# A change to a kernel

A Trainium2 kernel in raw Bass. Each change is traced through the code before it is run; then its result is given, and at the end why.

## The inputs

From the reference program:

~~~python
kernel_name = 'mk_decoder_preln_d4_seqx_r8_e7a077'
~~~

The reference program's inputs, by name, type and shape:

~~~text
x: float32 [8, 256, 128]
ctx_1024: float32 [8, 256, 128]
mask_Bx1xSxS2_ff0: float32 [8, 1, 256, 256]
L0_attn_w_attn: float32 [384, 128]
L0_attn_b_attn: float32 [384]
L0_attn_la_attn: float32 [32, 128]
L0_attn_lb_attn: float32 [384, 32]
L0_attn_w_proj: float32 [128, 128]
L0_attn_b_proj: float32 [128]
L0_attn_la_proj: float32 [32, 128]
L0_attn_lb_proj: float32 [128, 32]
L0_xattn_Wq: float32 [128, 128]
L0_xattn_bq: float32 [128]
L0_xattn_Wk: float32 [128, 128]
L0_xattn_bk: float32 [128]
L0_xattn_Wv: float32 [128, 128]
L0_xattn_bv: float32 [128]
L0_xattn_Wo: float32 [128, 128]
L0_xattn_bo: float32 [128]
L0_ffn_w_gate: int32 [384, 128]
L0_ffn_w_up: int32 [384, 128]
L0_ffn_w_down: int32 [128, 384]
L1_attn_Wq: float32 [128, 128]
L1_attn_Wk: float32 [128, 128]
L1_attn_Wv: float32 [128, 128]
L1_attn_Wo: float32 [128, 128]
L1_xattn_Wgq: float32 [64, 128]
L1_xattn_bgq: float32 [64]
L1_xattn_Wgk: float32 [64, 128]
L1_xattn_bgk: float32 [64]
L1_xattn_w_gate: float32 []
L1_xattn_b_gate: float32 []
L1_xattn_Wh: float32 [128, 128]
L1_xattn_bh: float32 [128]
L1_ffn_gate_w: float32 [8, 128]
L1_ffn_w1: float32 [8, 128, 512]
L1_ffn_w2: float32 [8, 512, 128]
L2_attn_Wq: float32 [128, 128]
L2_attn_Wk: float32 [128, 128]
L2_attn_Wv: float32 [128, 128]
L2_attn_Wo: float32 [128, 128]
L2_xattn_Wq: float32 [128, 128]
L2_xattn_Wk: float32 [128, 128]
L2_xattn_Wv: float32 [128, 128]
L2_ffn_gate_w: float32 [16, 128]
L2_ffn_w1: float32 [16, 128, 256]
L2_ffn_w2: float32 [16, 256, 128]
L3_xattn_wo_w: float32 [128, 128]
L3_xattn_wo_b: float32 [128]
L3_ffn_router_w: float32 [8, 128]
L3_ffn_expert_gate: float32 [8, 128, 256]
L3_ffn_expert_up: float32 [8, 128, 256]
L3_ffn_expert_down: float32 [8, 256, 128]
L3_ffn_shared_gate: float32 [128, 256]
L3_ffn_shared_up: float32 [128, 256]
L3_ffn_shared_down: float32 [256, 128]
~~~

## The kernel

This version passes the check below. Parts that the changes do not touch are left out, as marked.

~~~python
from contextlib import ExitStack
import numpy as np
import concourse.bass as bass
from concourse import mybir
F32 = mybir.dt.float32
BF16 = mybir.dt.bfloat16
I32 = mybir.dt.int32
ALU = mybir.AluOpType
ACT = mybir.ActivationFunctionType
AX = mybir.AxisListType
P = 128
B, S, D = 8, 256, 128
TPB = S // P
NT = B * TPB
H, HD = 16, 8
VW = HD + 1
BIG = -1.0e30
# ... lines 18 to 20 left out
        self.sem, self.n = sem, n
    def credit(self, eng):
        eng.sem_inc(self.sem, self.n)
    def now(self, b, k):
        return b * self.n + (self.n + k)
    def before(self, b, k):
        return b * self.n + k
class Chain:
    def __init__(self, eng, count):
        self.eng, self.count, self.k, self.b = eng, count, 0, 0
    def batch(self, b):
        self.b, self.k = b, 0
    def step(self, ins):
        ins.then_inc(self.count.sem, 1)
        self.k += 1
        self.eng.wait_ge(self.count.sem, self.count.now(self.b, self.k))
    def done(self):
        assert self.k == self.count.n, (self.k, self.count.n)
# ... lines 39 to 50 left out
class Mem:
    def __init__(self, nc, ctx):
        def sb(name, shape, dt=F32):
            return ctx.enter_context(nc.sbuf_tensor(name, shape, dt))
# ... lines 55 to 66 left out
        self.bias = sb("bias_rows", [1, 16, P])
        self.settled = ctx.enter_context(nc.semaphore("settled"))
    def settle(self, eng):
        eng.sem_inc(self.settled, 1)
def layernorm_scales(nc, mem, name, sem):
    with nc.Block() as block:
        @block.scalar
        def _(act):
            act.preload_act_table_set("natural_log_exp_and_others")
            nc.scalar.activation(mem.lnv[:], mem.mv[:, :, 1], ACT.Ln, bias=mem.eps[:]).then_inc(sem, 1)
            act.wait_ge(sem, 1)
            nc.scalar.activation(mem.rstd[:], mem.lnv[:], ACT.Exp, scale=-0.5).then_inc(sem, 1)
# ... lines 79 to 85 left out
def take_stats(nc, mem, dve, chain, b):
    for t in range(TPB):
        chain.step(nc.vector.bn_stats(mem.stats[:, t, :], mem.x[:, bass.ds(b * TPB + t, 1), :]))
        mem.settle(dve)
        chain.step(nc.vector.bn_aggr(mem.agg[:, t, :], mem.stats[:, t, :]))
        mem.settle(dve)
# ... lines 92 to 102 left out
def load_and_turn(nc, mem, w, dram):
    with ExitStack() as ctx:
        sems = ctx.enter_context(Semaphores(nc))
        def sb(name, shape, dt=F32):
            return ctx.enter_context(nc.sbuf_tensor(name, shape, dt))
# ... lines 108 to 141 left out
        def square(n):
            return dram[n]
        firsts = [(mem.x[:], dram["x"].rearrange("b (t p) d -> p (b t) d", p=P))]
        loads = [
            (w_attn[:], dram["L0_attn_w_attn"].rearrange("(j p) d -> p j d", p=P)),
            (lb_attn[:], dram["L0_attn_lb_attn"].rearrange("(j p) r -> p j r", p=P)),
            (lb_proj[:], dram["L0_attn_lb_proj"]), (la_attn[:], dram["L0_attn_la_attn"]),
            (la_proj[:], dram["L0_attn_la_proj"]),
            (mem.ctx[:], dram["ctx_1024"].rearrange("b (t p) d -> p (b t) d", p=P)),
            (ffn_int[:, 0, :], dram["L0_ffn_w_down"]),
            (ffn_int[:, 1, :].rearrange("p (j d) -> p j d", d=P), dram["L0_ffn_w_gate"].rearrange("(j p) d -> p j d", p=P)),
            (ffn_int[:, 2, :].rearrange("p (j d) -> p j d", d=P), dram["L0_ffn_w_up"].rearrange("(j p) d -> p j d", p=P)),
            (wgq[:], dram["L1_xattn_Wgq"]), (wgk[:], dram["L1_xattn_Wgk"]),
            (w["bgq"][:], dram["L1_xattn_bgq"].rearrange("(p a) -> p a", a=1)),
            (w["bgk"][:], dram["L1_xattn_bgk"].rearrange("(p a) -> p a", a=1)),
            (w["rope"][:], dram["rope"]),
            (w["w_gate"][:], dram["L1_xattn_w_gate"].rearrange("(p a) -> p a", a=1).to_broadcast([P, 1])),
            (w["b_gate"][:], dram["L1_xattn_b_gate"].rearrange("(p a) -> p a", a=1).to_broadcast([P, 1])),
        ]
        loads += [(nat[n][:], dram[n]) for n in SQUARE]
        loads += [(w[n][:], dram[n]) for n in DIRECT]
        loads += [(gate_nat[n][:], dram[n]) for n in gates]
        loads += [(mem.bias[0:1, k:k + dram[n].shape[0] // P, :],
                   dram[n].rearrange("(a j p) -> a j p", a=1, p=P)) for n, k in BIASES.items()]
# ... lines 166 to 173 stand in the diff
            @block.sync
            def _(sp):
                for dst, src in firsts:
                    sp.dma_start(dst, src).then_inc(first, 16)
                for dst, src in loads:
                    sp.dma_start(dst, src).then_inc(loaded, 16)
                for dst, src in late:
                    sp.dma_start(dst, src).then_inc(w["late"], 16)
            @block.gpsimd
            def _(pool):
                steps = Chain(pool, Count(built, 0))
                for dst in (mem.ident, mem.identb):
                    steps.step(nc.gpsimd.memset(dst[:], 0.0))
                    steps.step(nc.gpsimd.affine_select(out=dst[:], in_=dst[:], compare_op=ALU.not_equal, fill=1.0,
                                                       base=0, pattern=[[-1, P]], channel_multiplier=1))
                steps.step(nc.gpsimd.memset(w["causal"][:], 0.0))
                steps.step(nc.gpsimd.affine_select(out=w["causal"][:], in_=w["causal"][:], compare_op=ALU.is_ge,
                                                   fill=BIG, base=0, pattern=[[-1, P]], channel_multiplier=1))
                steps.step(nc.gpsimd.memset(w["strict"][:], 0.0))
                steps.step(nc.gpsimd.affine_select(out=w["strict"][:], in_=w["strict"][:], compare_op=ALU.is_gt,
                                                   fill=BIG, base=0, pattern=[[1, P]], channel_multiplier=-1))
                steps.step(nc.gpsimd.iota(w["offset"][:], pattern=[[1, P]], base=P, channel_multiplier=-1))
# ... lines 196 to 202 left out
                steps.step(nc.gpsimd.affine_select(out=tri[half:P, 1, 3 * half:S], in_=tri[half:P, 1, 3 * half:S],
                                                   compare_op=ALU.is_ge, fill=BIG, base=0, pattern=[[-1, half]],
                                                   channel_multiplier=1))
                for dst in (w["sel"][:],):
                    steps.step(nc.gpsimd.memset(dst, 0.0))
                    for off in (0, 32):
                        steps.step(nc.gpsimd.affine_select(out=dst, in_=dst, compare_op=ALU.not_equal, fill=1.0,
                                                           base=-off, pattern=[[-1, H], [0, P]], channel_multiplier=1))
                steps.step(nc.gpsimd.memset(w["rows"][:], 1.0))
                steps.step(nc.gpsimd.affine_select(out=w["rows"][:], in_=w["rows"][:], compare_op=ALU.is_ge, fill=0.0, base=0,
                                                   pattern=[[-HD, H]], channel_multiplier=1))
                steps.step(nc.gpsimd.affine_select(out=w["rows"][:], in_=w["rows"][:], compare_op=ALU.is_ge, fill=0.0,
                                                   base=HD - 1, pattern=[[HD, H]], channel_multiplier=-1))
                steps.step(nc.gpsimd.memset(w["neg_ones"][:], -1.0))
                steps.step(nc.gpsimd.memset(w["neg_tri"][:], -1.0))
                steps.step(nc.gpsimd.affine_select(out=w["neg_tri"][:], in_=w["neg_tri"][:], compare_op=ALU.is_ge,
                                                   fill=0.0, base=0, pattern=[[-1, P]], channel_multiplier=1))
                steps.step(nc.gpsimd.memset(w["ones"][:], 1.0))
                steps.step(nc.gpsimd.memset(w["earlier"][:], 1.0))
                steps.step(nc.gpsimd.affine_select(out=w["earlier"][:], in_=w["earlier"][:], compare_op=ALU.is_gt,
                                                   fill=0.0, base=0, pattern=[[1, P]], channel_multiplier=-1))
                steps.step(nc.gpsimd.memset(mem.ones_row[:], 1.0))
                steps.step(nc.gpsimd.memset(mem.eps[:], EPS))
                steps.step(nc.gpsimd.iota(w["desc_int"][:], pattern=[[-1, 16]], base=16, channel_multiplier=0))
# ... lines 227 to 251 left out
            def _(dve):
# ... lines 253 to 266 left out
                dve.wait_ge(moved_act, len(turns) // 2)
                dve.wait_ge(moved_dve, len(turns) // 2)
                for dst, src in ((w["L0_attn_w_attn"][:], lora[:, 0:3 * P]), (w["L0_attn_w_proj"][:], lora[:, 3 * P:4 * P])):
                    steps.step(nc.vector.scalar_tensor_tensor(dst, src, LORA_SCALE, dst, ALU.mult, ALU.add))
                for n in ("L2_attn_Wq", "L2_attn_Wk"):
                    a = w[n][:].rearrange("p (h d) -> p h d", d=HD)
                    r = w[n + "_rot"][:].rearrange("p (h d) -> p h d", d=HD)
                    steps.step(nc.vector.tensor_scalar(r[:, :, 0:HD // 2], a[:, :, HD // 2:HD], -1.0, None, ALU.mult))
                    steps.step(nc.vector.tensor_copy(r[:, :, HD // 2:HD], a[:, :, 0:HD // 2]))
                dve.wait_ge(built, w["built"])
                steps.step(nc.vector.tensor_copy(w["desc"][:], w["desc_int"][:]))
                steps.step(nc.vector.tensor_scalar(w["w_gate"][:], w["w_gate"][:], 0.5, None, ALU.mult))
                steps.step(nc.vector.tensor_scalar(w["b_gate"][:], w["b_gate"][:], 0.5, None, ALU.mult))
                dve.wait_ge(built, w["built"])
                steps.step(nc.vector.tensor_scalar(w["offset"][:], w["offset"][:], 3, None, ALU.bitwise_and))
# ... lines 282 to 287 stand in the diff
            (w["L3_ffn_up"][:, 8, :], dram["L3_ffn_shared_up"]),
            (w["L3_ffn_down"][:, 0:8, :, :], dram["L3_ffn_expert_down"].rearrange("e (c f) d -> f e c d", f=P)),
            (w["L3_ffn_down"][:, 8, :, :], dram["L3_ffn_shared_down"].rearrange("(c f) d -> f c d", f=P)),
    ]
    with nc.Block() as block:
        @block.sync
        def _(sp):
            for dst, src in loads:
                sp.dma_start(dst, src).then_inc(w["late"], 16)
    w["late_count"] += 16 * len(loads)
def multi_head(nc, mem, w, name, *, wq=None, wq_rot=None, wk=None, wk_rot=None, wv=None, wo, bq=None, bk=None, bv=None,
               bo=None, cross=False, lower=True, mask=None, dram_mask=None, scale=1.0, stick=False, relu=False):
    KEYS = (P, S) if lower else (S, S)
    FIRST = (0, P) if lower else (0, 0)
# ... lines 302 to 307 stand in the diff
        def sb(n, shape, dt=F32):
            return ctx.enter_context(nc.sbuf_tensor(f"{name}_{n}", shape, dt))
        def ps(n):
            return ctx.enter_context(nc.psum_tensor(f"{name}_{n}", [P, 512], F32))
        def count(n, k=1):
            return Count(sems(f"{name}_{n}"), k)
        h, hT = sb("h", [P, TPB, D]), sb("hT", [P, S])
        cT = sb("cT", [P, S]) if cross else hT
        qT = sb("qT", [P, S]) if wq is not None else hT
        kTm, kT = sb("kTm", [P, H, S]), sb("kT", [P, S])
        turned = sb("roped", [P, 4, S]) if rope else None
        v = sb("v", [P, TPB, H, VW])
        mx = sb("mx", [P, TPB, H])
        nm = w["nm"]
        probs = sb("probs", [P, RING, 2 * S])
        rec, y, yT = sb("rec", [P, TPB, H, 1]), sb("y", [P, TPB, D]), sb("yT", [P, S])
# ... lines 324 to 330 stand in the diff
        pair = psT[:, 0:S], psT[:, S:2 * S]
        scales = sems(f"{name}_scales")
        ones_set = sems(f"{name}_v_ones")
        s_h, s_hturned, s_hT, s_cT = count("h_ready"), count("h_turned"), count("hT_ready"), count("cT_ready")
        s_proj, s_q, s_k, s_v = count("projected"), count("q_ready"), count("k_ready", H), count("v_ready")
        s_score, s_max = count("scores_done", H), count("max_done", H)
        s_mturned, s_nm = count("max_turned"), count("neg_max_ready")
        s_logit, s_prob, s_pv = count("logits_done", H), count("probs_ready", H), count("pv_done", H)
# ... lines 339 to 346 stand in the diff
            if dram_mask is not None:
                @block.sync
                def _(sp):
                    s_mask.credit(sp)
                    with sp.Fori(0, B) as b:
                        sp.wait_ge(s_logit.sem, s_logit.before(b, H))
                        sp.dma_start(mrow[:], dram_mask[bass.ds(b, 1), 0, :, :].rearrange("a (t p) k -> p (a t) k", p=P)
                                     ).then_inc(s_mask.sem, 16)
            @block.gpsimd
            def _(pool):
                nc.gpsimd.memset(v[:], 1.0).then_inc(ones_set, 1)
                if cross:
                    s_cT.credit(pool)
                    with pool.Fori(0, B) as b:
                        if wk is not None:
                            pool.wait_ge(s_proj.sem, s_proj.before(b, 1))
                        else:
                            pool.wait_ge(s_k.sem, s_k.before(b, H))
                        mem.settle(pool)
                        nc.gpsimd.tensor_copy(cT[:], mem.ctxT[:, bass.ds(b * S, S)]).then_inc(s_cT.sem, 1)
# ... lines 367 to 379 stand in the diff
                    c.credit(pe)
                def project(dst, lhsT, rhs, bias):
                    last = nc.tensor.matmul(dst, lhsT, rhs, start=True, stop=bias is None)
                    if bias is not None:
                        last = nc.tensor.matmul(dst, bias[0], bias[1], start=False, stop=True)
                    return last
                def column_bias(k):
                    return None if k is None else (mem.bias[0:1, k, :], mem.ones_row[0:1, :])
                def row_bias(k):
                    return None if k is None else (mem.ones_row[0:1, 0:P], mem.bias[0:1, k, :])
                def score(g):
                    for t in range(TPB):
                        at = bank[g % RING][:, t * S:t * S + KEYS[t]]
                        masked = mask is not None or dram_mask is not None
# ... lines 394 to 397 left out
                        elif masked:
                            for j, (src, k0, k1) in enumerate(mask[t]):
                                last = nc.tensor.matmul(bank[g % RING][:, t * S + k0:t * S + k1], mem.identb[:], src,
                                                        start=False, stop=j == len(mask[t]) - 1, skip_group_check=True)
                    return last
                def logits(g):
                    for t in range(TPB):
                        n = S - FIRST[t]
                        at = bank[g % RING][:, AT[t]:AT[t] + n]
# ... lines 407 to 414 left out
                        for j, (m, one, u) in enumerate(parts):
                            q0 = AT[t] + u * P - FIRST[t]
                            last = nc.tensor.matmul(bank[g % RING][:, q0:q0 + P], m, one[:], start=False,
                                                    stop=j == len(parts) - 1, skip_group_check=True)
                    return last
                def remains(g):
                    for t in range(TPB):
                        n = S - FIRST[t]
                        at = bank[g % RING][:, AT[t]:AT[t] + n]
                        nc.tensor.matmul(at, kTm[:, g, t * P:(t + 1) * P], qT[:, FIRST[t]:S],
                                         start=True, stop=False, skip_group_check=True)
                        last = nc.tensor.matmul(at, w["neg_tri"][:], soft[:, g, AT[t]:AT[t] + n], start=False, stop=False, skip_group_check=True)
                        if t == 0:
                            nc.tensor.matmul(bank[g % RING][:, P:S], w["neg_ones"][:], soft[:, g, AT[1]:AT[1] + P],
                                             start=False, stop=False, skip_group_check=True)
                        last = nc.tensor.matmul(bank[g % RING][:, AT[t]:AT[t] + P], mem.identb[:], w["strict"][:], start=False,
                                                stop=True, skip_group_check=True)
                    return last
                def weigh(g):
                    for u in range(TPB):
                        tiles = [t for t in range(TPB) if FIRST[t] <= u * P]
                        for j, t in enumerate(tiles):
                            q0 = AT[t] + u * P - FIRST[t]
                            last = nc.tensor.matmul(O[:, u, g, :], probs[:, g % RING, q0:q0 + P], v[:, t, g, :],
                                                    start=j == 0, stop=j == len(tiles) - 1)
                    return last
                with pe.Fori(0, B) as b:
# ... lines 442 to 444 left out
                    mem.settle(pe)
# ... lines 446 to 448 left out
                    if wq is not None:
# ... lines 450 to 455 left out
                        mem.settle(pe)
# ... lines 457 to 470 left out
                    if not stick:
                        for g in range(H):
                            pe.wait_ge(s_max.sem, s_max.now(b, g - RING + 1))
                            pe.wait_ge(s_k.sem, s_k.now(b, g + 1))
                            score(g).then_inc(s_score.sem, 1)
                        pe.wait_ge(s_max.sem, s_max.now(b, H))
                        pe.wait_ge(s_hT.sem, s_hT.now(b, 1))
                        mem.settle(pe)
                        for t in range(TPB):
                            last = nc.tensor.transpose(psT[0:H, t * P:(t + 1) * P], mx[:, t, :], mem.ident[:])
                        last.then_inc(s_mturned.sem, 1)
                        pe.wait_ge(s_nm.sem, s_nm.now(b, 1))
                    else:
                        for g in range(H):
# ... lines 485 to 495 stand in the diff
                            pe.wait_ge(s_prob.sem, s_prob.now(b, g - RING + 1))
                            logits(g).then_inc(s_logit.sem, 1)
                        if g >= LAG:
                            pe.wait_ge(s_prob.sem, s_prob.now(b, g - LAG + 1))
                            mem.settle(pe)
                            weigh(g - LAG).then_inc(s_pv.sem, 1)
                    pe.wait_ge(s_y.sem, s_y.now(b, 1))
                    mem.settle(pe)
                    for t in range(TPB):
                        last = nc.tensor.transpose(psT[:, S + t * P:S + (t + 1) * P], y[:, t, :], mem.ident[:])
                    last.then_inc(s_yturned.sem, 1)
                    pe.wait_ge(s_yT.sem, s_yT.now(b, 1))
                    if wq is None:
                        pe.wait_ge(s_x.sem, s_x.before(b, 1))
                        mem.settle(pe)
                    mem.settle(pe)
                    for t in range(TPB):
                        last = project(psK[:, t * P:(t + 1) * P], yT[:, t * P:(t + 1) * P], wo, row_bias(bo))
                    last.then_inc(s_out.sem, 1)
            @block.scalar
# ... lines 516 to 521 stand in the diff
                        act.wait_ge(s_proj.sem, s_proj.before(b, 1))
                    else:
                        act.wait_ge(s_logit.sem, s_logit.before(b, H))
                    nc.scalar.copy(hT[:], pair[0]).then_inc(s_hT.sem, 1)
                    if wq is not None and not rope:
                        act.wait_ge(s_proj.sem, s_proj.now(b, 1))
                        act.wait_ge(s_logit.sem, s_logit.before(b, H))
                        if stick:
# ... lines 530 to 539 stand in the diff
                        act.wait_ge(s_pv.sem, s_pv.now(b, g - RING + 1))
                        nc.scalar.activation(probs[:, g % RING, 0:WIDTH], bank[g % RING][:, 0:WIDTH], ACT.Exp,
                                             scale=1.0 if stick else scale
                                             ).then_inc(s_prob.sem, 1)
                    act.wait_ge(s_yturned.sem, s_yturned.now(b, 1))
                    act.wait_ge(s_out.sem, s_out.before(b, 1))
                    nc.scalar.copy(yT[:], pair[1]).then_inc(s_yT.sem, 1)
            @block.vector
            def _(dve):
                for c in (s_h, s_k, s_v, s_y, s_x, chain) + ((s_z, s_min, s_soft) if stick else (s_max, s_nm)) + ((s_q,) if rope else ()):
                    c.credit(dve)
                steps = Chain(dve, chain)
                dve.wait_ge(scales, 2)
                dve.wait_ge(ones_set, 1)
                with dve.Fori(0, B) as b:
# ... lines 555 to 561 left out
                    dve.wait_ge(s_logit.sem, s_logit.before(b, H))
# ... lines 563 to 569 left out
                        nc.vector.tensor_tensor(qT[:], turned[:, 0, :], turned[:, 1, :], ALU.add).then_inc(s_q.sem, 1)
                        steps.step(nc.vector.tensor_tensor(turned[:, 2, :], turned[:, 2, :], turned[:, 3, :], ALU.add))
                        keys = turned[:, 2, :]
                    dve.wait_ge(s_pv.sem, s_pv.before(b, H))
                    source = (pair[1] if wq is not None else tile2(mem.ctx, b))
                    if wq is not None:
                        source = source.rearrange("p (t h e) -> p t h e", t=TPB, h=H)
                    else:
                        mem.settle(dve)
                        source = source.rearrange("p t (h e) -> p t h e", h=H)
                    nc.vector.tensor_copy(v[:, :, :, 0:HD], source).then_inc(s_v.sem, 1)
                    if wq is not None and not rope:
                        steps.step(nc.vector.tensor_copy(kT[:], keys))
                        keys = kT[:]
# ... lines 584 to 596 stand in the diff
                            dve.wait_ge(s_score.sem, s_score.now(b, g + 1))
                            if KEYS[0] == S:
                                last = nc.vector.tensor_reduce(mx[:, :, g:g + 1], bank[g % RING][:].rearrange("p (t k) -> p t k", t=TPB),
                                                               AX.X, ALU.max)
                            else:
                                for t in range(TPB):
                                    last = nc.vector.tensor_reduce(mx[:, t, g:g + 1], bank[g % RING][:, t * S:t * S + KEYS[t]],
                                                                   AX.X, ALU.max)
                            last.then_inc(s_max.sem, 1)
                        dve.wait_ge(s_mturned.sem, s_mturned.now(b, 1))
                        steps.step(nc.vector.tensor_scalar(nm[0:H, :], psT[0:H, 0:S], -1.0, None, ALU.mult))
                        nc.vector.scalar_tensor_tensor(nm[32:32 + H, :], psT[0:H, 0:S], -1.0, nm[0:H, :], ALU.mult,
                                                       ALU.subtract).then_inc(s_nm.sem, 1)
                    dve.wait_ge(s_pv.sem, s_pv.now(b, H))
# ... lines 611 to 628 left out
                    mem.settle(dve)
                    take_stats(nc, mem, dve, steps, b)
                    steps.done()
def single_head(nc, mem, w, name, kind):
# ... lines 633 to 635 left out
    with ExitStack() as ctx:
        sems = ctx.enter_context(Semaphores(nc))
        def sb(n, shape, dt=F32):
            return ctx.enter_context(nc.sbuf_tensor(f"{name}_{n}", shape, dt))
        def ps(n):
            return ctx.enter_context(nc.psum_tensor(f"{name}_{n}", [P, 512], F32))
        def count(n, k=1):
            return Count(sems(f"{name}_{n}"), k)
# ... lines 644 to 654 left out
        s_h, s_hturned, s_hT, s_cT, s_vc = (count(n) for n in ("h_ready", "h_turned", "hT_ready", "cT_ready", "v_copied"))
        s_proj, s_kv, s_q = count("projected"), count("v_ready"), count("qk_ready")
        s_score, s_tanh, s_neg, s_exp = count("scores_done"), count("tanh_ready"), count("neg_ready"), count("exp_ready")
        s_eturned, s_eT, s_pv = count("e_turned"), count("eT_ready"), count("pv_done")
        s_y, s_yturned, s_yT, s_out, s_x = (count(n) for n in ("y_ready", "y_turned", "yT_ready", "out_done", "x_done"))
        chain = count("dve_chain", 8 + 2 * gnosis + dilated)
        layernorm_scales(nc, mem, name, scales)
        with nc.Block() as block:
            @block.gpsimd
            def _(pool):
                if not dilated:
                    s_cT.credit(pool)
                    with pool.Fori(0, B) as b:
                        pool.wait_ge(s_score.sem, s_score.before(b, 1))
                        pool.wait_ge(s_proj.sem, s_proj.before(b, 1))
                        mem.settle(pool)
                        nc.gpsimd.tensor_copy(cT[:], mem.ctxT[:, bass.ds(b * S, S)]).then_inc(s_cT.sem, 1)
            @block.tensor
            def _(pe):
                for c in (s_hturned, s_proj, s_score, s_eturned, s_pv, s_yturned, s_out):
                    c.credit(pe)
                with pe.Fori(0, B) as b:
                    pe.wait_ge(s_h.sem, s_h.now(b, 1))
                    pe.wait_ge(s_hT.sem, s_hT.before(b, 1))
                    mem.settle(pe)
# ... lines 680 to 683 left out
                    if not dilated:
# ... lines 685 to 687 left out
                        mem.settle(pe)
# ... lines 689 to 703 left out
                    mem.settle(pe)
# ... lines 705 to 715 left out
                    if gnosis:
                        pe.wait_ge(s_tanh.sem, s_tanh.before(b, 1))
                        mem.settle(pe)
# ... lines 719 to 724 left out
                    mem.settle(pe)
# ... lines 726 to 737 left out
                    mem.settle(pe)
# ... lines 739 to 743 left out
                    if gnosis:
                        pe.wait_ge(s_y.sem, s_y.now(b, 1))
                        pe.wait_ge(s_x.sem, s_x.before(b, 1))
                        mem.settle(pe)
                        for t in range(TPB):
                            last = nc.tensor.transpose(psY[:, S + t * P:S + (t + 1) * P], y[:, t, :], mem.ident[:])
                        last.then_inc(s_yturned.sem, 1)
                        pe.wait_ge(s_yT.sem, s_yT.now(b, 1))
                        mem.settle(pe)
                        for t in range(TPB):
                            at = psY[:, t * P:(t + 1) * P]
                            nc.tensor.matmul(at, yT[:, t * P:(t + 1) * P], w["L1_xattn_Wh"][:], start=True, stop=False)
                            last = nc.tensor.matmul(at, mem.ones_row[0:1, 0:P], mem.bias[0:1, BIASES["L1_xattn_bh"], :],
                                                    start=False, stop=True)
                        last.then_inc(s_out.sem, 1)
            @block.scalar
            def _(act):
# ... lines 761 to 766 stand in the diff
                    nc.scalar.copy(hT[:], psT[:, 0:S]).then_inc(s_hT.sem, 1)
                    if gnosis:
                        act.wait_ge(s_proj.sem, s_proj.now(b, 1))
                        nc.scalar.activation(gT[:, 0, :], psQ[0:GN, 0:S], ACT.Tanh, bias=w["bgq"][:])
                        nc.scalar.activation(gT[:, 1, :], psQ[0:GN, S:2 * S], ACT.Tanh, bias=w["bgk"][:]).then_inc(s_q.sem, 1)
                        act.wait_ge(s_score.sem, s_score.now(b, 1))
                        act.wait_ge(s_neg.sem, s_neg.before(b, 1))
                        nc.scalar.activation(sig[:], psG[:].rearrange("p (t k) -> p t k", t=TPB), ACT.Tanh,
                                             bias=w["b_gate"][:], scale=w["w_gate"][:]).then_inc(s_tanh.sem, 1)
                    if causal:
                        act.wait_ge(s_proj.sem, s_proj.now(b, 1))
                        nc.scalar.copy(qT[:], psQ[:, 0:S])
                        nc.scalar.copy(kT[:], psQ[:, S:2 * S]).then_inc(s_q.sem, 1)
                    act.wait_ge(s_neg.sem, s_neg.now(b, 1))
                    act.wait_ge(s_eturned.sem, s_eturned.before(b, 1))
                    act.wait_ge(s_x.sem, s_x.before(b, 1))
                    for t in range(TPB):
                        src = mixed[:, t, 0:KEYS[t]] if gnosis else psS[:, t * S:t * S + KEYS[t]]
                        last = nc.scalar.activation(e[:, t, 0:KEYS[t]], src, ACT.Exp, bias=neg[:, t:t + 1],
# ... lines 786 to 799 left out
            def _(dve):
# ... lines 801 to 804 left out
                with dve.Fori(0, B) as b:
# ... lines 806 to 812 left out
                    if gnosis:
                        mem.settle(dve)
# ... lines 815 to 849 left out
                    mem.settle(dve)
# ... lines 851 to 854 left out
def normalize_and_turn(nc, mem, w, name, hT, h_all=None, router=None):
    with ExitStack() as ctx:
        sems = ctx.enter_context(Semaphores(nc))
        def sb(n, shape, dt=F32):
            return ctx.enter_context(nc.sbuf_tensor(f"{name}_{n}", shape, dt))
        def count(n, k=1):
            return Count(sems(f"{name}_{n}"), k)
# ... lines 862 to 865 left out
        s_h, s_turned, s_hT, s_all, s_routed, s_logits = (count(n) for n in (
            "h_ready", "h_turned", "hT_ready", "hT_kept", "routed", "logits_kept"))
        chain = count("norm_chain", 1 + (h_all is not None))
        layernorm_scales(nc, mem, name, scales)
        with nc.Block() as block:
            @block.vector
            def _(dve):
# ... lines 873 to 876 left out
                with dve.Fori(0, B) as b:
# ... lines 878 to 880 left out
                    if h_all is not None:
                        dve.wait_ge(s_h.sem, s_h.now(b, 1))
                        mem.settle(dve)
# ... lines 884 to 890 left out
            def _(pe):
                for c in (s_turned,) + ((s_routed,) if router else ()):
                    c.credit(pe)
                with pe.Fori(0, B) as b:
                    pe.wait_ge(s_h.sem, s_h.now(b, 1))
                    pe.wait_ge(s_hT.sem, s_hT.before(b, 1))
                    mem.settle(pe)
# ... lines 898 to 900 left out
                    if router:
# ... lines 902 to 904 left out
                        mem.settle(pe)
# ... lines 906 to 909 left out
            def _(act):
                for c in (s_hT, s_all):
                    c.credit(act)
                with act.Fori(0, B) as b:
# ... lines 914 to 919 left out
                    mem.settle(act)
                    nc.scalar.copy(hT[:, bass.ds(b * S, S)], part[:]).then_inc(s_all.sem, 1)
def turn_scaled(nc, mem, w, name, h_all, score, hsT):
    with ExitStack() as ctx:
        sems = ctx.enter_context(Semaphores(nc))
        def count(n, k=1):
            return Count(sems(f"{name}_{n}"), k)
        hs = ctx.enter_context(nc.sbuf_tensor(f"{name}_hs", [P, TPB, D], F32))
        psT = ctx.enter_context(nc.psum_tensor(f"{name}_psX", [P, 512], F32))
        s_hs, s_turned, s_kept = count("scaled"), count("scaled_turned"), count("scaled_kept")
        with nc.Block() as block:
# ... lines 931 to 938 left out
            def _(pe):
                s_turned.credit(pe)
                with pe.Fori(0, B) as b:
                    pe.wait_ge(s_hs.sem, s_hs.now(b, 1))
                    pe.wait_ge(s_kept.sem, s_kept.before(b, 1))
                    mem.settle(pe)
# ... lines 945 to 948 left out
            def _(act):
                s_kept.credit(act)
                with act.Fori(0, B) as b:
                    act.wait_ge(s_turned.sem, s_turned.now(b, 1))
                    mem.settle(act)
                    nc.scalar.copy(hsT[:, bass.ds(b * S, S)], psT[:, 0:S]).then_inc(s_kept.sem, 1)
def experts(nc, mem, w, name, members, func, gates=None, stats=True):
    J = len(members)
# ... lines 957 to 959 left out
    U, G = len(units), len(groups)
    glu = members[0][2] is not None
    with ExitStack() as ctx:
        sems = ctx.enter_context(Semaphores(nc))
        def sb(n, shape, dt=F32):
            return ctx.enter_context(nc.sbuf_tensor(f"{name}_{n}", shape, dt))
        def ps(n):
            return [ctx.enter_context(nc.psum_tensor(f"{name}_{n}{i}", [P, 512], F32)) for i in range(2)]
        def count(n, k=1):
            return Count(sems(f"{name}_{n}"), k)
# ... lines 970 to 974 left out
        s_up, s_act, s_hid, s_down, s_add = (count("up_done", U), count("act_done", U), count("hidden_ready", U), count("down_done", J),
                                             count("added", J))
        if not glu:
            s_hid = s_act
        chain = count("dve_chain", 5 * stats + (gates is not None))
        with nc.Block() as block:
            @block.tensor
            def _(pe):
# ... lines 983 to 985 left out
                def down(b, j):
                    pe.wait_ge(s_hid.sem, s_hid.now(b, (j + 1) * G))
                    pe.wait_ge(s_add.sem, s_add.now(b, back(j, J) + 1))
                    mem.settle(pe)
# ... lines 990 to 994 left out
                with pe.Fori(0, B) as b:
                    for u, (j, g) in enumerate(units):
                        source, w1, wup, _, _ = members[j]
                        pe.wait_ge(s_hid.sem, s_hid.now(b, back(u, U) + 1))
                        mem.settle(pe)
                        for bank, weight in ((psG, w1), (psU, wup)):
                            if weight is None:
                                continue
                            for i, c in enumerate(g):
                                last = nc.tensor.matmul(bank[u % 2][:, i * S:(i + 1) * S], weight[:, c * P:(c + 1) * P],
                                                        source[:, bass.ds(b * S, S)], start=True, stop=True)
                        last.then_inc(s_up.sem, 1)
                        if g is groups[-1] and j > 0:
                            down(b, j - 1)
                    down(b, J - 1)
# ... lines 1010 to 1015 stand in the diff
                        act.wait_ge(s_up.sem, s_up.now(b, u + 1))
                        if glu:
                            act.wait_ge(s_hid.sem, s_hid.now(b, back(u, U) + 1))
                            dst = act_out[:, u % 2, 0:n, :]
                        else:
                            act.wait_ge(s_down.sem, s_down.now(b, back(j, J) + 1))
                            dst = hid[:, j % 2, g[0]:g[0] + n, :]
                        nc.scalar.activation(dst, psG[u % 2][:, 0:n * S].rearrange("p (c s) -> p c s", c=n), func
                                             ).then_inc(s_act.sem, 1)
            @block.vector
            def _(dve):
                for c in (s_add,) + ((chain,) if chain.n else ()) + ((s_hid,) if glu else ()):
                    c.credit(dve)
                steps = Chain(dve, chain)
# ... lines 1030 to 1041 left out
                with dve.Fori(0, B) as b:
                    steps.batch(b)
                    if gates is not None:
                        dve.wait_ge(s_add.sem, s_add.before(b, J))
                        mem.settle(dve)
                        steps.step(nc.vector.tensor_copy(gate[:], tile2(gates, b)))
                    for u, (j, g) in enumerate(units):
                        n = len(g)
                        if glu:
                            dve.wait_ge(s_act.sem, s_act.now(b, u + 1))
# ... lines 1052 to 1058 left out
                    if stats:
                        dve.wait_ge(s_add.sem, s_add.now(b, J))
                        mem.settle(dve)
                        take_stats(nc, mem, dve, steps, b)
                    steps.done()
def route_expert_choice(nc, mem, w, name, logits, gates, E, keep):
    with ExitStack() as ctx:
        sems = ctx.enter_context(Semaphores(nc))
        def sb(n, shape, dt=F32):
            return ctx.enter_context(nc.sbuf_tensor(f"{name}_{n}", shape, dt))
        def sem(n):
            return sems(f"{name}_{n}")
        R = B * E
# ... lines 1072 to 1077 left out
        chain, e_done, turned, back_turned = sem("chain"), sem("exp_done"), sem("rows_turned"), sem("gates_turned")
        d = {}
        with nc.Block() as block:
# ... lines 1081 to 1105 left out
            def _(act):
                act.wait_ge(chain, 2)
                nc.scalar.activation(ex[:], ex[:], ACT.Exp).then_inc(e_done, 1)
# ... lines 1109 to 1126 left out
def route_top2(nc, mem, w, name, logits, gates, E, capacity):
    with ExitStack() as ctx:
        sems = ctx.enter_context(Semaphores(nc))
        def sb(n, shape, dt=F32):
            return ctx.enter_context(nc.sbuf_tensor(f"{name}_{n}", shape, dt))
# ... lines 1132 to 1134 left out
        probs, rest, equal, count = sb("probs", wide), sb("rest", wide), sb("equal", wide), sb("count", wide)
# ... lines 1136 to 1140 left out
        chain, e_done, ranked = sem("chain"), sem("exp_done"), sem("ranked")
        with nc.Block() as block:
            @block.scalar
            def _(act):
                nc.scalar.activation(probs[:], logits[:], ACT.Exp, scale=-1.0).then_inc(e_done, 1)
            @block.tensor
            def _(pe):
                pe.wait_ge(chain, 14)
                nc.tensor.matmul(psR[:, 0, :, :], w["earlier"][:], count[:], start=True, stop=True)
                nc.tensor.matmul(psR[:, 1, :, :], w["ones"][:], count[:], start=True, stop=True).then_inc(ranked, 1)
            @block.vector
            def _(dve):
# ... lines 1153 to 1159 left out
                steps.step(nc.vector.tensor_tensor(count[:], one[0][:], one[1][:], ALU.add))
# ... lines 1161 to 1174 left out
def route_top1(nc, mem, w, name, logits, gates, score, E):
    with ExitStack() as ctx:
        sems = ctx.enter_context(Semaphores(nc))
        def sb(n, shape, dt=F32):
            return ctx.enter_context(nc.sbuf_tensor(f"{name}_{n}", shape, dt))
# ... lines 1180 to 1182 left out
        chain, e_done = sem("chain"), sem("exp_done")
        with nc.Block() as block:
# ... lines 1185 to 1192 left out
            def _(act):
                act.wait_ge(chain, 1)
                nc.scalar.activation(score[:], top[:, :, 0], ACT.Exp, scale=-1.0).then_inc(e_done, 1)
def decoder(nc, dram, out):
    with ExitStack() as ctx:
        def sb(name, shape, dt=F32):
            return ctx.enter_context(nc.sbuf_tensor(name, shape, dt))
        mem = Mem(nc, ctx)
        w = {n: sb("wT_" + n, [P, P]) for n in SQUARE + DIRECT}
        w["L0_attn_w_attn"] = sb("wT_L0_attn", [P, 3 * P])
        w["L2_attn_Wq_rot"], w["L2_attn_Wk_rot"] = sb("wT_L2_q_rot", [P, P]), sb("wT_L2_k_rot", [P, P])
        w["L0_ffn_w_gate"], w["L0_ffn_w_up"] = sb("wT_L0_gate", [P, HID0]), sb("wT_L0_up", [P, HID0])
        w["L0_ffn_w_down"] = sb("wT_L0_down", [P, 3, P])
        w["L1_xattn_Wgq"], w["L1_xattn_Wgk"] = sb("wT_L1_gq", [P, GN]), sb("wT_L1_gk", [P, GN])
        w["bgq"], w["bgk"] = sb("bgq", [GN, 1]), sb("bgk", [GN, 1])
        w["w_gate"], w["b_gate"] = sb("w_gate", [P, 1]), sb("b_gate", [P, 1])
        w["rope"] = sb("rope_cos_sin", [P, 2, S])
        w["L1_ffn_gate_w"], w["L2_ffn_gate_w"], w["L3_ffn_router_w"] = sb("wT_r1", [P, 8]), sb("wT_r2", [P, 16]), sb("wT_r3", [P, 8])
# ... lines 1211 to 1217 stand in the diff
        w["strict"] = sb("strict", [P, P], BF16)
        w["offset"] = sb("offset", [P, P], I32)
        w["sel"], w["nm"] = sb("sel", [P, H, P], BF16), sb("neg_max", [P, S], BF16)
        w["rows"] = sb("head_rows", [P, H])
        w["neg_tri"], w["neg_ones"], w["ones"], w["earlier"] = (sb(n, [P, P]) for n in ("neg_tri", "neg_ones", "ones", "earlier"))
        w["desc"], w["desc_int"] = sb("desc", [P, 16]), sb("desc_int", [P, 16], I32)
        w["late"] = ctx.enter_context(nc.semaphore("experts_loaded"))
        load_and_turn(nc, mem, w, dram)
        causal = [[(w["causal"][:], 0, P)], [(w["causal"][:], P, S)]]
        trinity = [[(w["trinity"][:, 0, 0:P], 0, P)], [(w["trinity"][:, 1, :], 0, S)]]
        qk = float(HD) ** -0.5
        W0 = w["L0_attn_w_attn"]
        multi_head(nc, mem, w, "L0a", wq=W0[:, 0:P], wk=W0[:, P:2 * P], wv=W0[:, 2 * P:3 * P], wo=w["L0_attn_w_proj"][:],
                   bq=0, bk=1, bv=2, bo=3, mask=causal, scale=qk)
# ... lines 1232 to 1245 left out
        load_last_experts(nc, w, dram)
# ... lines 1247 to 1249 left out
        with nc.sbuf_tensor("hT2", [P, NT * P], F32) as hT, nc.sbuf_tensor("logits2", [P, NT, 16], F32) as logits, \
# ... lines 1251 to 1253 left out
            experts(nc, mem, w, "L2f", [(hT, w["L2_ffn_w1"][:, e, :], None, w["L2_ffn_w2"][:, e, :, :], e) for e in range(16)],
                    ACT.Gelu, gates)
        single_head(nc, mem, w, "L3a", "dilated")
        multi_head(nc, mem, w, "L3x", wo=w["L3_xattn_wo_w"][:], bo=9, cross=True, lower=False,
                   dram_mask=dram["mask_Bx1xSxS2_ff0"], scale=1.0, relu=True)
# ... lines 1259 to 1273 left out
_INS = ["x", "ctx_1024", "mask_Bx1xSxS2_ff0", "L0_attn_w_attn", "L0_attn_b_attn", "L0_attn_la_attn", "L0_attn_lb_attn",
# ... lines 1275 to 1279 left out
        "L2_xattn_Wq", "L2_xattn_Wk", "L2_xattn_Wv", "L2_ffn_gate_w", "L2_ffn_w1", "L2_ffn_w2", "L3_xattn_wo_w",
# ... lines 1281 to 1289 left out
def kernel(**inputs):
# ... lines 1291 to 1293 left out
    arrays, dram = {}, {}
    for name in _INS + ["rope"]:
# ... lines 1296 to 1299 left out
        dram[name] = nc.dram_tensor(f"in_{name}_dram", a.shape, mybir.dt.from_np(a.dtype), kind="ExternalInput").ap()
    out = nc.dram_tensor("out_0_dram", (B, S, D), F32, kind="ExternalOutput").ap()
    decoder(nc, dram, out)
    r = _run(nc, [arrays], core_ids=[0])
    return r.results[0]["out_0_dram"]
~~~

## The check

Each version is built for the chip and then run in the instruction-level simulator with its race detector on. The run must end, and the outputs must be finite and agree with the reference within bounds. A version can fail by a data race, a semaphore race, a deadlock, NaN or inf, wrong values, a read of memory that it has not written, or a refusal by the build. The simulator fills memory that was never written with NaN and refuses most reads of bytes that still belong to an earlier tile. The race detector takes semaphore waits and drains, with what follows from them, as order. Queue order serves between TensorE's matmuls and transposes, except in the row-tile case below; on another engine it does not order a compute instruction's write after an earlier compute instruction's read, whatever the distance. It also counts as data races, when nothing orders them, two engines on one PSUM bank and 32-partition quadrant, reads included; two matmuls from different row tiles of one tiling mode into one bank and quadrant; and two Pool instructions in which different Q7 cores both read or both write the same 16 partitions, the cores being counted from each operand's start partition. A wait on an engine's compute instruction covers its earlier compute instructions. Most reads of SBUF or PSUM bytes last written under another tensor's name are refused, padding included.

## Change 1, to the kernel above

~~~diff
--- before.py
+++ after.py
@@ -166,8 +166,6 @@
         late = [
             (w["L1_ffn_w1"], dram["L1_ffn_w1"].rearrange("e d f -> d e f")),
             (w["L1_ffn_w2"], dram["L1_ffn_w2"].rearrange("e (c f) d -> f e c d", f=P)),
-            (w["L2_ffn_w1"][:], dram["L2_ffn_w1"].rearrange("e d f -> d e f")),
-            (w["L2_ffn_w2"][:], dram["L2_ffn_w2"].rearrange("e (c f) d -> f e c d", f=P)),
         ]
         w["late_count"] = 16 * len(late)
         with nc.Block() as block:
@@ -282,6 +280,8 @@
                 steps.step(nc.vector.tensor_scalar(w["same"][:], w["offset"][:], 0.0, BIG, ALU.is_gt, ALU.mult))
 def load_last_experts(nc, w, dram):
     loads = [
+            (w["L2_ffn_w1"], dram["L2_ffn_w1"].rearrange("e d f -> d e f")),
+            (w["L2_ffn_w2"], dram["L2_ffn_w2"].rearrange("e (c f) d -> f e c d", f=P)),
             (w["L3_ffn_gate"][:, 0:8, :], dram["L3_ffn_expert_gate"].rearrange("e d f -> d e f")),
             (w["L3_ffn_gate"][:, 8, :], dram["L3_ffn_shared_gate"]),
             (w["L3_ffn_up"][:, 0:8, :], dram["L3_ffn_expert_up"].rearrange("e d f -> d e f")),
@@ -302,6 +302,7 @@
     AT = (0, S)
     WIDTH = S + S - FIRST[1]
     RING, LAG = 4, 3
+    QUADS = H // 4
     rope = wq_rot is not None
     with ExitStack() as ctx:
         sems = ctx.enter_context(Semaphores(nc))
@@ -324,7 +325,7 @@
         proj = sb("proj", [P, TPB, D]) if relu else None
         mrow = sb("mrow", [P, TPB, S]) if dram_mask is not None else None
         if stick:
-            z, soft = sb("z", [P, H, WIDTH]), sb("softplus", [P, H, WIDTH])
+            z, soft = w["scores"][:, 0:H * WIDTH].rearrange("p (h n) -> p h n", h=H), sb("softplus", [P, H, WIDTH])
         psT, psQ, psK, psO = ps("psT"), ps("psQ"), ps("psK"), ps("psO")
         bank = [ps(f"bank{i}") for i in range(RING)]
         O = psO[:, 0:TPB * H * VW].rearrange("p (t h e) -> p t h e", t=TPB, h=H)
@@ -339,8 +340,8 @@
         s_y, s_yturned, s_yT, s_out, s_x = (count("y_ready"), count("y_turned"), count("yT_ready"),
                                             count("out_done"), count("x_done"))
         s_mask = count("mask_loaded", 16)
-        s_z, s_min, s_act, s_ln = count("z_copied", H), count("z_clamped"), count("exp_done"), count("ln_done")
-        s_soft, s_cut = count("softplus_ready"), count("softplus_masked")
+        s_z, s_min, s_act, s_ln = count("z_copied", H), count("z_clamped", QUADS), count("exp_done", QUADS), count("ln_done", QUADS)
+        s_soft, s_cut = count("softplus_ready", QUADS), count("softplus_masked", QUADS)
         chain = count("dve_chain", 8 + 3 * rope + relu + (wq is not None and not rope))
         layernorm_scales(nc, mem, name, scales)
         with nc.Block() as block:
@@ -367,13 +368,14 @@
                 if stick:
                     s_cut.credit(pool)
                     with pool.Fori(0, B) as b:
-                        pool.wait_ge(s_soft.sem, s_soft.now(b, 1))
-                        mem.settle(pool)
-                        for t in range(TPB):
-                            d = soft[:, :, AT[t]:AT[t] + P]
-                            last = nc.gpsimd.affine_select(out=d, in_=d, compare_op=ALU.is_gt, fill=0.0, base=0,
-                                                           pattern=[[0, H], [1, P]], channel_multiplier=-1)
-                        last.then_inc(s_cut.sem, 1)
+                        for c in range(QUADS):
+                            pool.wait_ge(s_soft.sem, s_soft.now(b, c + 1))
+                            mem.settle(pool)
+                            for t in range(TPB):
+                                d = soft[:, 4 * c:4 * c + 4, AT[t]:AT[t] + P]
+                                last = nc.gpsimd.affine_select(out=d, in_=d, compare_op=ALU.is_gt, fill=0.0, base=0,
+                                                               pattern=[[0, 4], [1, P]], channel_multiplier=-1)
+                            last.then_inc(s_cut.sem, 1)
             @block.tensor
             def _(pe):
                 for c in (s_hturned, s_proj, s_score, s_mturned, s_logit, s_pv, s_yturned, s_out):
@@ -485,11 +487,12 @@
                             pe.wait_ge(s_z.sem, s_z.now(b, g - RING + 1))
                             pe.wait_ge(s_k.sem, s_k.now(b, g + 1))
                             logits(g).then_inc(s_logit.sem, 1)
-                        pe.wait_ge(s_cut.sem, s_cut.now(b, 1))
                     pe.wait_ge(s_v.sem, s_v.now(b, 1))
                     pe.wait_ge(s_y.sem, s_y.before(b, 1))
                     for g in range(H + LAG):
                         if g < H and stick:
+                            pe.wait_ge(s_cut.sem, s_cut.now(b, g // 4 + 1))
+                            pe.wait_ge(s_z.sem, s_z.now(b, min(H, H - RING + g + 1)))
                             pe.wait_ge(s_prob.sem, s_prob.now(b, g - RING + 1))
                             remains(g).then_inc(s_score.sem, 1)
                         elif g < H:
@@ -516,6 +519,7 @@
             def _(act):
                 for c in (s_hT, s_yT) + (s_prob,) + ((s_act, s_ln) if stick else ()) + ((s_q,) if wq is not None and not rope else ()):
                     c.credit(act)
+                act.preload_act_table_set("natural_log_exp_and_others")
                 with act.Fori(0, B) as b:
                     act.wait_ge(s_hturned.sem, s_hturned.now(b, 1))
                     if wq is not None:
@@ -530,10 +534,12 @@
                             act.wait_ge(s_score.sem, s_score.before(b, H))
                         nc.scalar.mul(qT[:], psQ[:, 0:S], scale if stick else 1.0).then_inc(s_q.sem, 1)
                     if stick:
-                        act.wait_ge(s_min.sem, s_min.now(b, 1))
-                        nc.scalar.activation(soft[:], soft[:], ACT.Exp).then_inc(s_act.sem, 1)
-                        act.wait_ge(s_act.sem, s_act.now(b, 1))
-                        nc.scalar.activation(soft[:], soft[:], ACT.Ln, bias=1.0).then_inc(s_ln.sem, 1)
+                        for c in range(QUADS):
+                            d = soft[:, 4 * c:4 * c + 4, :]
+                            act.wait_ge(s_min.sem, s_min.now(b, c + 1))
+                            nc.scalar.activation(d, d, ACT.Exp).then_inc(s_act.sem, 1)
+                            act.wait_ge(s_act.sem, s_act.now(b, c + 1))
+                            nc.scalar.activation(d, d, ACT.Ln, bias=1.0).then_inc(s_ln.sem, 1)
                     for g in range(H):
                         done = s_score if stick else s_logit
                         act.wait_ge(done.sem, done.now(b, g + 1))
@@ -584,13 +590,18 @@
                     for g in range(H):
                         nc.vector.tensor_scalar(kTm[:, g, :], keys, w["rows"][:, g:g + 1], None, ALU.mult).then_inc(s_k.sem, 1)
                     if stick:
-                        for g in range(H):
-                            dve.wait_ge(s_logit.sem, s_logit.now(b, g + 1))
-                            nc.vector.tensor_copy(z[:, g, :], bank[g % RING][:, 0:WIDTH]).then_inc(s_z.sem, 1)
-                        dve.wait_ge(s_z.sem, s_z.now(b, H))
-                        nc.vector.tensor_scalar(soft[:], z[:], 40.0, None, ALU.min).then_inc(s_min.sem, 1)
-                        dve.wait_ge(s_ln.sem, s_ln.now(b, 1))
-                        nc.vector.tensor_tensor(soft[:], soft[:], z[:], ALU.max).then_inc(s_soft.sem, 1)
+                        for c in range(QUADS + 1):
+                            if c < QUADS:
+                                for g in range(4 * c, 4 * c + 4):
+                                    dve.wait_ge(s_logit.sem, s_logit.now(b, g + 1))
+                                    nc.vector.tensor_copy(z[:, g, :], bank[g % RING][:, 0:WIDTH]).then_inc(s_z.sem, 1)
+                                dve.wait_ge(s_z.sem, s_z.now(b, 4 * c + 4))
+                                nc.vector.tensor_scalar(soft[:, 4 * c:4 * c + 4, :], z[:, 4 * c:4 * c + 4, :], 40.0, None,
+                                                        ALU.min).then_inc(s_min.sem, 1)
+                            if c > 0:
+                                dve.wait_ge(s_ln.sem, s_ln.now(b, c))
+                                d = soft[:, 4 * c - 4:4 * c, :]
+                                nc.vector.tensor_tensor(d, d, z[:, 4 * c - 4:4 * c, :], ALU.max).then_inc(s_soft.sem, 1)
                     else:
                         dve.wait_ge(s_mturned.sem, s_mturned.before(b, 1))
                         for g in range(H):
@@ -761,6 +772,7 @@
                 mine = (s_hT, s_exp, s_eT) + ((s_q, s_tanh, s_yT) if gnosis else ()) + ((s_q,) if causal else ())
                 for c in mine:
                     c.credit(act)
+                act.preload_act_table_set("exp_and_others")
                 with act.Fori(0, B) as b:
                     act.wait_ge(s_hturned.sem, s_hturned.now(b, 1))
                     act.wait_ge(s_score.sem, s_score.before(b, 1))
@@ -1010,6 +1022,7 @@
             @block.scalar
             def _(act):
                 s_act.credit(act)
+                act.preload_act_table(func)
                 with act.Fori(0, B) as b:
                     for u, (j, g) in enumerate(units):
                         n = len(g)
@@ -1211,7 +1224,9 @@
         shared = sb("experts_L1_L3", [P, 8 * 512 + 8 * 4 * P])
         w["L1_ffn_w1"] = shared[:, 0:8 * 512].rearrange("p (e f) -> p e f", e=8)
         w["L1_ffn_w2"] = shared[:, 8 * 512:].rearrange("p (e c d) -> p e c d", e=8, c=4)
-        w["L2_ffn_w1"], w["L2_ffn_w2"] = sb("L2_w1", [P, 16, 256]), sb("L2_w2", [P, 16, 2, P])
+        w["scores"] = sb("scores_L1_experts_L2", [P, 16 * 256 + 16 * 2 * P])
+        w["L2_ffn_w1"] = w["scores"][:, 0:16 * 256].rearrange("p (e f) -> p e f", e=16)
+        w["L2_ffn_w2"] = w["scores"][:, 16 * 256:].rearrange("p (e c d) -> p e c d", e=16, c=2)
         w["L3_ffn_gate"], w["L3_ffn_up"] = (shared[:, i * 9 * 256:(i + 1) * 9 * 256].rearrange("p (e f) -> p e f", e=9) for i in range(2))
         w["L3_ffn_down"] = shared[:, 2 * 9 * 256:3 * 9 * 256].rearrange("p (e c d) -> p e c d", e=9, c=2)
         w["causal"], w["same"], w["trinity"] = sb("causal", [P, P], BF16), sb("same", [P, P], BF16), sb("trinity", [P, TPB, S], BF16)
~~~

### Trace

1. The hunks in order.
 - `late` loses the two L2 expert loads, so `w["late_count"]` starts at 16*2 instead of 16*4.
 - `load_last_experts` gains those two loads at the front of its list, and `late_count` rises by 16 per load there.
 - `QUADS = H // 4` = 4.
 - `z` becomes a view of `w["scores"]`. `soft` keeps its own tensor.
 - `s_min`, `s_act`, `s_ln`, `s_soft` and `s_cut` go from n=1 to n=4.
 - The Pool masking, the ACT Exp/Ln pair, the DVE clamp and the DVE max are split into four groups of four heads.
 - TensorE drops the single `s_cut` wait and waits per `g`, with a new `s_z` wait, on banks `g % 4`.
 - Table preloads are added in `multi_head`, `single_head` and `experts`.
 - One tensor of 16*256 + 16*2*128 = 8192 F32 replaces the two L2 weight tensors.

2. Space and shape of `z`. `lower` with FIRST = (0, 128) gives WIDTH = 256 + 256 - 128 = 384, so H*WIDTH = 6144, inside 8192. The view `[P, 16, 384]` is legal. If the stick call had `lower=False`, WIDTH would be 512 and H*WIDTH exactly 8192, which still fits. The persistent bytes are unchanged (4096 + 4096 F32 before and after), and the 24 KiB `z` tensor disappears. Space falls.

3. Do the L2 weights and `z` overlap in time? The first loader no longer writes L2 weights, so nothing pending from it lands on `scores`. Their new writer is `load_last_experts`, placed after the omitted lines 1232 to 1245. The tensor's name is `scores_L1_experts_L2`. `wq_rot` weights exist only for `L2_attn`, and L0 is called with `mask=causal`, so the stick layer is evidently L1, although its call itself is left out. The same function already overwrites `shared`, which holds the L1 experts, so it has to follow all of L1. Both uses have the same tensor name, so the rule on another tensor's bytes does not apply. `z` is written before it is read in each batch.

4. Does the L2 expert read wait for its moved DMA? `experts` for "L2f" is traced after `load_last_experts`, where `late_count` is 32 plus 16 times the longer list. The line waiting on `w["late"]` is left out. If it takes `w["late_count"]` when an expert layer is traced, L2f waits for the whole total and the data has landed. A full total is safe for DMAs sharing one semaphore, whereas an intermediate count over DMAs in flight together would not be; the Trainium skill, in its DMA page, says only the full increments mean that all data landed. An unseen wait written for specific layers only would be a residual risk. Nothing printed shows one.

5. Semaphore values. `now(b,k)` is b*n + n + k. For `s_cut`, n=4: `credit` gives 4, and in b=0 TensorE waits 5 for g=0..3, 6 for g=4..7 and 8 for g=12..15. Pool increments four times, once per `c`, on `last`. In b=7 the final wait is 28+4+4 = 36 and the total is 4 + 32 = 36. DVE increments `s_min` for c=0..3 and `s_soft` for c=1..4, four each. ACT increments `s_act` and `s_ln` four times each. The credits are still on the producing engines: Pool for `s_cut`, ACT for `s_act` and `s_ln`, DVE for the others. Here each of these semaphores has one producing engine, whose credit comes before its compute increments, and this leaves no ambiguous wait.

6. Deadlock? TensorE issues all 16 `logits` before any `remains`. `logits(4)` waits for `s_z` 1, `logits(15)` for 12. DVE at c=0 copies heads 0-3 and clamps group 0; at c=1 it copies heads 4-7, clamps group 1, then waits `s_ln` 1, which ACT reaches from `s_min` 1 alone. The middle trip c=2 has the same form. At c=4 only `s_ln` 4 is awaited, whose `s_min` 4 came at c=3. ACT finishes its four groups before the first probability, while `remains(4)` waits `s_prob` 1. ACT's groups depend only on clamps and thus on `logits`, already issued ahead. No cycle results.

7. PSUM banks with the early `remains`. Previously the last `s_cut` implied every z copy was done; now group 0 can be masked while heads 12 to 15 are still being copied. Can `remains(0)` hit bank 0 while DVE reads head 12? The wait is min(16, 16-4+0+1) = 13, so head 12 has been read. g=1 waits 14, g=2 waits 15, g=3 waits 16, and later trips stay at 16. ACT then reads bank 0 only after the last clamp, and thus after all 16 z copies. `remains(4)` waits for `s_prob` 1 before reusing bank 0. This closes exactly.

8. Data flow inside `soft`. Group c covers heads 4c to 4c+3, and `remains(g)` reads only head g, including `soft[:, g, AT[1]:AT[1] + P]`, which is in the same group. Clamp after the wait on 4c+4 z copies, Exp after `s_min`, Ln after `s_act`, max after `s_ln`, masking after `s_soft`, matmul after `s_cut`: every link has a semaphore. While DVE clamps group c, ACT and Pool touch other groups, disjoint bytes. The max reads z of group c-1, covered by the `s_z` wait at the previous trip. Two masking instructions cover t=0 and t=1; both start at partition 0, so the same core serves the same partitions, and the columns [0,128) and [256,384) are disjoint. `pattern=[[0, 4], [1, P]]` matches `[P, 4, P]`.

9. Reuse in the next batch. Could a z copy of batch 1 overwrite z still being read by max of batch 0, since DVE queue order does not order a write after a read? The last max raises `s_soft` 4, Pool raises `s_cut` 4, `remains(12)` follows, and batch 1 `logits(0)` is later on TensorE. The copy's `dve.wait_ge(s_logit.sem, s_logit.now(b, g + 1))` closes the chain. The same wait stands ahead of batch 1's clamp, so TensorE reads of `soft` from batch 0 are finished; the skill's TensorE page states that matmuls complete in program order. Pool's in-place reads and ACT's are earlier in that chain too.

10. Operands and preloads. `d, d, z` in the max are SBUF operands starting at partition 0, so no quadrant mismatch arises. `nc.scalar.activation(d, d, ...)` takes 3-D SBUF views. The new AP entries in the load list drop `[:]` correctly, as `w["L1_ffn_w1"]` did. `preload_act_table_set("natural_log_exp_and_others")` has both Exp and Ln; `exp_and_others` has Exp and tanh, which `single_head` uses. `preload_act_table(func)` is a name not used elsewhere in the printed code. `func` is an activation enum and the `experts` loop uses only that function. The skill states that the compiler places loads before activations that need one, so the preload moves time, not values.

11. Weighing. The riskiest new access is `remains(0..3)` writing a bank that DVE may still be copying, and the `min(H, H - RING + g + 1)` wait closes it. The shared `scores` bytes are separated by moving the loads past L1. The only remaining doubt is in omitted lines: the `late` wait for L2f and the position of the stick call. No printed line shows a fault, so the forecast is a pass.

Verdict before the run: it passes the check (chance of passing: 86 in 100).

### Result

The version passed the check.

## Why change 1 passed

A near version failed with a data race:

~~~text
PsumBankConflict: PSUM bank conflict (core 0): DVE READ(L1a_bank0) and the earlier PE WRITE(L1a_bank0) both use PSUM bank 4, partitions 0-31, and nothing orders them: the earlier instruction is PE instruction #3951 and engine DVE is only synchronized with PE instructions through #3938.
Prior Instruction I-2586 :  PE Matmult out=[dt.float32@L1a_bank0_set+256:[[512, 128], [1, 128]]] in=[dt.bfloat16@strict_set:[[128, 128], [1, 128]], dt.bfloat16@identb_set:[[128, 128], [1, 128]]] start_tensor_calc=False stop_tensor_calc=True tile_size=(128, 128) tile_position=(0, 0)  update:S[L1a_scores_done]++1
[cut]
~~~

From that version to this one:

~~~diff
--- before.py
+++ after.py
@@ -493,4 +493,5 @@
                         if g < H and stick:
                             pe.wait_ge(s_cut.sem, s_cut.now(b, g // 4 + 1))
+                            pe.wait_ge(s_z.sem, s_z.now(b, min(H, H - RING + g + 1)))
                             pe.wait_ge(s_prob.sem, s_prob.now(b, g - RING + 1))
                             remains(g).then_inc(s_score.sem, 1)
~~~

The riskiest point is TensorE starting `remains` on a bank that DVE has not finished copying. Before the change, a single `s_cut` wait stood behind all 16 z copies: the clamp waited for `s_z.now(b, H)`. Now group 0 is masked early, and `logits(15)` only needs 12 copies, so heads 12 to 15 may still sit in the four banks when `remains(0)` is ready. `s_prob.now(b, g - RING + 1)` adds nothing for g = 0 to 3. The line `pe.wait_ge(s_z.sem, s_z.now(b, min(H, H - RING + g + 1)))` closes it: g = 0 to 3 wait for 13, 14, 15 and 16 copies, the last head in each bank.

The near version lacks only that line. Its message shows a DVE read of `L1a_bank0` against a PE write from `strict` and `identb` that updates `L1a_scores_done`: the last matmul of a `remains`. DVE was synchronized only through PE #3938, before #3951. The head is not named; likely `remains(0)` against the copy of head 12.

The deciding rule is in the check and in the skill's PSUM page: two engines may not use one bank and quadrant unordered. By the code, the write could also replace logits not yet copied.

On a chip. No chip run of this version is shown, and a pass in the simulator leaves that open.

The trace in hindsight. The forecast was right, and step 7 decided it: its counts 13, 14, 15 and 16 are correct, and the near version's message shows the conflict it described.

Step 6 has one false reason: "depend only on clamps and thus on `logits`, already issued ahead". `logits(12)` waits for 9 z copies, and DVE copies head 8 only at c=2, after waiting `s_ln.now(b, 1)`; so later logits and clamps depend on ACT's first group. There is still no cycle, because `s_ln` 1 needs only `s_min` 1.

Steps 3 and 4 rested on left-out lines: the stick call's place and the wait on `w["late"]`. The pass, and the name `L1a` in the message, settle those doubts for the simulator.

To carry over. When one wait on a whole phase is split into waits per group, list what the old wait also covered, here the last PSUM reads by another engine, and check that each bank's last reader is waited for before its first rewrite.
